# A change to a kernel

A Trainium2 kernel in raw Bass. Each change is traced through the code before it is run; then its result is given, and at the end why.

## The inputs

From the reference program:

~~~python
kernel_name = 'mk_gnn_ffn_d2_gnn_r16_5e4a3f'
~~~

The reference program's inputs, by name, type and shape:

~~~text
x: float32 [3125, 256]
src: int32 [53125]
dst: int32 [53125]
L0_gnn_Wl0: float32 [256, 512]
L0_gnn_bl0: float32 [512]
L0_gnn_Wr0: float32 [256, 512]
L0_gnn_gamma0: float32 [512]
L0_gnn_beta0: float32 [512]
L0_gnn_Wl1: float32 [512, 512]
L0_gnn_bl1: float32 [512]
L0_gnn_Wr1: float32 [512, 512]
L0_gnn_gamma1: float32 [512]
L0_gnn_beta1: float32 [512]
L0_gnn_Wl2: float32 [512, 256]
L0_gnn_bl2: float32 [256]
L0_gnn_Wr2: float32 [512, 256]
L0_gnn_gamma2: float32 [256]
L0_gnn_beta2: float32 [256]
L0_ffn_W_fx: float32 [256, 512]
L0_ffn_b_fx: float32 [512]
L0_ffn_W_x: float32 [256, 512]
L0_ffn_b_x: float32 [512]
L0_ffn_W_slice: float32 [64, 64]
L0_ffn_b_slice: float32 [64]
L0_ffn_W_q: float32 [64, 64]
L0_ffn_W_k: float32 [64, 64]
L0_ffn_W_v: float32 [64, 64]
L0_ffn_W_out: float32 [512, 256]
L0_ffn_b_out: float32 [256]
L0_ffn_temperature: float32 [1, 8, 1, 1]
L1_gnn_W1: float32 [256, 256]
L1_gnn_b1: float32 [256]
L1_gnn_W2: float32 [256, 256]
L1_gnn_b2: float32 [256]
L1_gnn_a: float32 [1]
L1_ffn_Wr: float32 [256, 8]
L1_ffn_br: float32 [8]
L1_ffn_ln_g: float32 [8, 256]
L1_ffn_ln_b: float32 [8, 256]
L1_ffn_W1: float32 [8, 256, 1024]
L1_ffn_b1: float32 [8, 1024]
L1_ffn_W2: float32 [8, 1024, 256]
L1_ffn_b2: float32 [8, 256]
~~~

## The kernel

This version passes the check below. Parts that the changes do not touch are left out, as marked.

~~~python
import concourse.bass as bass
from concourse import mybir
from contextlib import ExitStack, contextmanager
P = 128
N = 3125
EDGES = 53125
F = 256
HID = 512
T = -(-N // P)
TAIL = N - (T - 1) * P
BT = 5
NB = T // BT
BC = BT * P
# ... lines 14 to 30 left out
AHEAD = BT + 3
# ... lines 32 to 53 left out
fp32, fp16, i32, u32 = mybir.dt.float32, mybir.dt.float16, mybir.dt.int32, mybir.dt.uint32
ALU, ACT, AX = mybir.AluOpType, mybir.ActivationFunctionType, mybir.AxisListType
class Order:
    def __init__(self, eng, sem):
        self.eng, self.sem, self.base, self.n, self.turn, self.per = eng, sem, 0, 0, None, 0
    def mark(self, ins):
        ins.then_inc(self.sem, 1)
        self.n += 1
    def settle(self):
        if self.turn is None:
            self.eng.wait_ge(self.sem, self.base + self.n)
        else:
            self.eng.wait_ge(self.sem, self.turn * self.per + (self.base + self.n))
    @contextmanager
    def loop(self, count, per):
        self.base, self.n = self.base + self.n, 0
        with self.eng.Fori(0, count) as i:
            self.turn, self.per = i, per
            yield i
            assert self.n == per, (self.n, per)
        self.base, self.n, self.turn = self.base + count * per, 0, None
    @contextmanager
    def loop_from(self, first, end, per):
        self.base, self.n = self.base + self.n - first * per, 0
        with self.eng.Fori(first, end) as i:
            self.turn, self.per = i, per
            yield i
            assert self.n == per, (self.n, per)
        self.base, self.n, self.turn = self.base + end * per, 0, None
def build(nc, x, src, dst, w, out):
    ctx = ExitStack()
    with ctx:
# ... lines 86 to 91 left out
        def runs(ap, **k):
            return ap.rearrange("p (a b) -> p a b", **k)
# ... lines 94 to 105 left out
        tarena = sb("tarena", [P, 4 * T * P + 2 * T])
        xrows = sb("xrows", [P, T, F])
        wl = sb("wl", [P, 2048])
        wr = sb("wr", [P, 2048])
        feat = sb("feat", [P, 4, BC])
        late = sb("late", [P, T * P])
# ... lines 112 to 115 left out
        ident = sb("ident", [P, P])
        ident16 = sb("ident16", [P, P], fp16)
        ones = sb("ones", [P, P])
# ... lines 119 to 129 left out
        amax = sb("amax", [P, T])
        sc = sb("sc", [P, 8])
# ... lines 132 to 142 left out
        ps = ctx.enter_context(nc.psum_tensor("ps", [P, 8, 512], fp32))
# ... lines 144 to 181 left out
        urow = feat[:, 2:4, :].rearrange("p a b -> p (a b)").rearrange("p (t c) -> p t c", c=F)
# ... lines 183 to 201 left out
        wconv = [wr[:, 1024 + k * 512:1536 + k * 512].rearrange("p (d c) -> p d c", d=2) for k in range(2)]
        bconv = [late[:, k * F:(k + 1) * F] for k in range(2)]
        slope = late[:, 512:513]
        rdeg = late[:, 520:520 + BT]
        rows2 = tarena[:, 0:T * F].rearrange("p (t c) -> p t c", t=T)
        zrows, negrows = (runs(harena[:, T * (F + 2) // 2 + k * BT * F:T * (F + 2) // 2 + (k + 1) * BT * F], a=BT) for k in range(2))
        urows = runs(harena[:, 0:BT * F], a=BT)
        conv_halves = []
        for k in range(2):
            c0 = k * T * (2 * F + 2)
            conv_halves.append((runs(h16[:, c0:c0 + T * (F + 2)], a=T), runs(h16[:, c0 + T * (F + 2):c0 + T * (2 * F + 2)], a=T)))
# ... lines 213 to 218 stand in the diff
        evec = late[:, 768:768 + 96]
        xn = runs(tarena[:, T * F:2 * T * F], a=T)
        hot_lane = runs(tarena[:, 0:2 * T * P], a=2 * T)
        hot_column = harena[:, 0:2 * T * 2 * SC].rearrange("p (j v c) -> p j v c", j=2 * T, v=2)
# ... lines 223 to 225 left out
        xin = [runs(harena[:, 4096 + s * CT * F:4096 + (s + 1) * CT * F], a=CT) for s in range(2)]
        xeT = [runs(harena[:, 5120 + s * 2 * CAP:5120 + (s + 1) * 2 * CAP], a=2) for s in range(2)]
        yrow = [runs(harena[:, 6170 + s * CT * F:6170 + (s + 1) * CT * F], a=CT) for s in range(2)]
# ... lines 229 to 273 left out
        chunk_used = [sem(f"chunk_used{q}") for q in range(NB)]
# ... lines 275 to 277 left out
        sc_col, sc_row, sc_pow, sc_all, sc_ready = map(sem, ("scale_columns", "scale_across", "scale_power", "scale_spread", "scale_ready"))
        ad_turned = [sem(f"ad_turned{s}") for s in range(TURNS)]
        ad_out = [sem(f"ad_stored{s}") for s in range(TURNS)]
        def fresh(tag, *names):
            return [sem(f"{tag}_{n}") for n in names]
# ... lines 283 to 290 left out
        conv = fresh("conv_entry", "rows", "transposed", "copied", "products", "hi", "lo")
        c_bank, c_ones, c_square, c_norm, c_sum, c_deg, c_hi, c_read, c_h, c_x = fresh(
            "conv", "bank_summed", "ones", "squares", "norms", "squares_summed", "degrees", "hi", "sums_read", "hidden", "x")
        r_rows, r_tps, r_tcp, r_lg, r_lgc = fresh("route", "rows", "transposed", "copied", "logits", "logits_copied")
        r_dve, r_pe, r_act, r_const, r_hot = fresh("route", "dve", "pe", "act", "numbers", "one_hots")
        e_xn, xn_stored, r_rank = fresh("expert", "rows", "rows_stored", "ranks")
# ... lines 297 to 300 left out
        e_tps, e_xe, e_hps, e_gelu, e_yps, e_b, e_y = fresh("expert", "transposed", "inputs", "hidden", "gelus", "outputs", "biased", "rows_out")
        moe_stored, y_added, y_used, out_stored = fresh("moe", "stored", "rows_added", "rows_used", "out_stored")
        block = ctx.enter_context(nc.Block())
# ... lines 304 to 310 stand in the diff
            def turn(t, i):
                first(t, i)
                if third_early and (not isinstance(t, int) or t >= 2):
                    third(t - 2, (i - 2) % BT)
                if not isinstance(t, int) or t >= 1:
                    second(t - 1, (i - 1) % BT)
                if not third_early and (not isinstance(t, int) or t >= 2):
                    third(t - 2, (i - 2) % BT)
            for t in range(BT):
                turn(t, t)
            with blocks as b:
                for i in range(BT):
                    turn(b * BT + i, i)
            if third_early:
                third(T - 2, BT - 2)
            second(T - 1, BT - 1)
            if not third_early:
                third(T - 2, BT - 2)
            third(T - 1, BT - 1)
        def nothing(t, i):
# ... lines 331 to 336 stand in the diff
        @block.sync
        def _(sp):
            sp.wait_ge(filled, 2)
# ... lines 340 to 356 left out
            with sp.Fori(0, NG // LOOK - 1) as i:
                for s in range(LOOK):
                    sp.wait_ge(compared, LOOK * i + (s + 1))
                    sp.dma_start(krow[:, s, :], key_rows[bass.ds(i * (LOOK * GE) + (s + LOOK) * GE, GE)].partition_broadcast(P)).then_inc(krow_in[s], 16)
            sp.wait_ge(idx_ready, NG)
            sp.wait_ge(keys_dve, 5)
            def load_chunks(table, b, done):
                for q in range(NB):
                    sp.wait_ge(chunk_used[q], done)
                    sp.dma_start(chunk_flat[q], table[:, bass.ds(b, 1), q * BT * BC:(q + 1) * BT * BC].rearrange("p o e -> p (o e)")).then_inc(chunk_in[q], 16)
# ... lines 367 to 371 left out
            def load_even(n):
                b, q = n // NB, n % NB
                sp.wait_ge(chunk_used[q], b + 1)
# ... lines 375 to 406 left out
            for q in range(NB):
                sp.wait_ge(chunk_used[q], FIRST[3] + 4 * NB + 1)
# ... lines 409 to 441 left out
        def _(pool):
# ... lines 443 to 471 left out
            nc.gpsimd.tensor_copy(ident16[:, :], ident[:, :]).then_inc(consts_ready, 1)
# ... lines 473 to 497 left out
            pool.wait_ge(chunk_used[NB - 1], FIRST[3] + 1)
# ... lines 499 to 505 left out
            for k in range(2):
                pool.dma_start(wconv[k], w[f"L1_gnn_W{k + 1}"].rearrange("(d p) f -> p d f", p=P)).then_inc(late_w, 16)
                pool.dma_start(bconv[k], w[f"L1_gnn_b{k + 1}"].partition_broadcast(P)).then_inc(late_w, 16)
            pool.dma_start(slope, w["L1_gnn_a"].partition_broadcast(P)).then_inc(late_w, 16)
# ... lines 510 to 515 left out
            with pool.Fori(0, NB) as b:
                for i in range(BT):
                    pool.wait_ge(f_sw, b * BT + (i + 1))
                    pool.wait_ge(f_sum, b * BT + (i + 1))
                    pool.nop(nofuse=True)
# ... lines 521 to 533 stand in the diff
            pool.sem_inc(y_used, 2)
            def gather_rows(c):
                for i in range(UNITS_OF[c]):
                    j = UNIT_AT[c] + i
# ... lines 538 to 563 left out
        def _(act):
            def wait(s, value):
                act.wait_ge(s, value)
                if not isinstance(value, int):
                    act.nop(nofuse=True)
# ... lines 569 to 573 left out
            def clear(table, b):
                act.dma_start(table[:, b, :].rearrange("p (k c) -> p k c", c=ZW), zeros16[:, 0:ZW].unsqueeze(1).to_broadcast([P, AROW // ZW, ZW])).then_inc(zeroed, 16)
# ... lines 576 to 588 left out
            def ln_sqrt(k):
                wait(ln_var, k)
                nc.scalar.activation(ln_s[:, :], ln_r[:, :], ACT.Sqrt).then_inc(ln_std, 1)
            def bn_sqrt(k, n):
                wait(ln_var, k)
                nc.scalar.activation(bn_k[:, 1, 0:n], bn_k[:, 0, 0:n], ACT.Sqrt).then_inc(ln_std, 1)
# ... lines 595 to 621 left out
            rows, hi, lo, tps, tcopied, rps, rdone = ent[0]
            hh, _ = halves(F)
# ... lines 624 to 657 left out
            for l in (1, 2):
                rows, hi, lo, tps, tcopied, rps, rdone = ent[l]
                nfo = DIMS[l][1]
                hh, _ = halves(HID)
                wait(bn_done, l)
                wait(sc_ready, l)
                def high_rows(b, tiles):
                    for i in tiles:
                        wait(tps, b * BT + (i + 2))
                        t = bass.ds(b * BT + i, 1)
                        if l == 1:
                            nc.scalar.activation(hh[:, t, :], ps[:, i % 4:i % 4 + 1, :], ACT.Copy, scale=scale_of(1)[:, 0:1]).then_inc(hi, 1)
                        else:
                            nc.scalar.activation(halves(F)[0][:, t, :], ps[:, i % 4:i % 4 + 1, 0:F], ACT.Copy, scale=scale_of(2)[:, 0:1]).then_inc(hi, 1)
# ... lines 672 to 685 left out
                if l == 1:
                    turn_adjacency(0, NB + 3)
                    wait(c_sum, 1)
                    nc.scalar.activation(w3norm, ps[:, 7, SCOL - 1:SCOL], ACT.Sqrt, scale=float(HID)).then_inc(c_norm, 1)
                    turn_adjacency(NB + 3, NB * NB)
                bn_sqrt(2 + l, nfo)
            rows, lo, tps = ent[3]
            wait(bn_done, 3)
            with act.Fori(0, NB) as b:
                wait(tps, b * BT + 1)
                for f in range(2):
                    nc.scalar.activation(feat[:, f, :], tfeat[:, f, nodes(b)], ACT.Relu,
                                         bias=bn_k[:, 3, f:f + 1], scale=bn_k[:, 0, f:f + 1]).then_inc(rows, 1)
# ... lines 699 to 703 left out
            def transposed_copy(b, i, tps, tcp, bank, columns, base=0):
                wait(tps, b * BT + (base + BT + i + 1))
                nc.scalar.activation(columns, ps[:, bank, 0:F].rearrange("p (f c) -> p f c", f=2), ACT.Copy).then_inc(tcp, 1)
            def f_copy(t, i):
                wait(f_tps, t + 1)
                nc.scalar.activation(feat[:, 0:2, i * P:(i + 1) * P], ps[:, 7, 0:F].rearrange("p (f c) -> p f c", f=2), ACT.Copy).then_inc(f_tcp, 1)
            def f_exps(t, i):
                wait(f_sub, t + 2)
                nc.scalar.activation(logit[:, i % 3, :], logit[:, i % 3, :], ACT.Exp).then_inc(f_exp, 1)
            def f_weights(t, i):
# ... lines 714 to 759 stand in the diff
                    wait(ln_var, b * 2 + (NB + 6 + k))
                    nc.scalar.activation(ln_s[:, blk], ln_r[:, blk], ACT.Sqrt).then_inc(ln_std, 1)
                for i in range(BT):
                    transposed_copy(b, i, r_tps, r_tcp, 5 + i % 2, feat[:, 0:2, i * P:(i + 1) * P])
                wait(e_xn, b * BT + BT)
                act.dma_start(xn_rows[bass.ds(b * BC, BC), :].rearrange("(t p) d -> p t d", p=P), xn[:, blk, :]).then_inc(xn_stored, 16)
# ... lines 766 to 768 left out
            nc.scalar.activation(evec, ps[:, 6, 0:96], ACT.Copy).then_inc(r_act, 1)
# ... lines 770 to 781 left out
        def _(dve):
# ... lines 783 to 790 left out
            def step(ins):
                o.mark(ins)
                o.settle()
# ... lines 794 to 815 left out
            def fold_weights():
                dve.wait_ge(fold_in, 16 * 5)
                step(V.tensor_scalar(temp_row, temp_row, 0.1, 5.0, ALU.max, ALU.min))
                V.reciprocal(rtemp[0:1, :], temp_row).then_inc(fold_dve, 1)
                dve.wait_ge(fold_pe, 2)
                V.tensor_copy(wxT.rearrange("p h d -> p (h d)"), ps[0:DH, 0:4, :].rearrange("p k c -> p (k c)")).then_inc(fold_dve, 1)
            def fold_products():
# ... lines 823 to 826 left out
                V.tensor_tensor(bias_raw.rearrange("p (h g) -> p h g", h=HEADS), ps[0:1, 3, :].rearrange("p (h g) -> p h g", h=HEADS),
                                bsl_row.unsqueeze(1).to_broadcast([1, HEADS, G]), ALU.add).then_inc(fold_dve, 1)
                for d in range(2):
                    V.tensor_tensor(wxs[:, d, :].rearrange("p (h g) -> p h g", h=HEADS), ps[:, 1 + d, :].rearrange("p (h g) -> p h g", h=HEADS),
                                    rtemp.unsqueeze(2).to_broadcast([P, HEADS, G]), ALU.mult).then_inc(fold_dve, 1)
# ... lines 832 to 857 left out
            def half_scale(k, cols):
                V.tensor_reduce(scale_of(k)[:, 2:3], amax[:, 0:cols], AX.X, ALU.max).then_inc(sc_col, 1)
                scale_power(k)
                scale_back(k)
            def scale_power(k):
                dve.wait_ge(sc_row, k)
                step(V.tensor_reduce(sc1[:, 0:1], ps[0:1, 7, SCOL:SCOL + P], AX.X, ALU.max))
                step(V.tensor_scalar(sc1[:, 1:2], sc1[:, 0:1], 1e-30, None, ALU.max))
                V.tensor_scalar(sc1[:, 2:3].bitcast(i32), sc1[:, 1:2].bitcast(i32), 0x7F800000, None, ALU.bitwise_and).then_inc(sc_pow, 1)
            def scale_back(k):
                own = scale_of(k)
                dve.wait_ge(sc_all, k)
                step(V.tensor_scalar(own[:, 1:2], ps[:, 7, SCOL + P:SCOL + P + 1], 2.0 ** -13, None, ALU.mult))
                V.reciprocal(own[:, 0:1], own[:, 1:2]).then_inc(sc_ready, 1)
# ... lines 872 to 876 left out
            def block_releases():
                o.mark(V.tensor_copy(row_group, row_group_i))
                for b in range(NB):
                    o.mark(V.scalar_tensor_tensor(out=ejunk[0][0:ER, 0:RW].rearrange("p (a c) -> p a c", a=RQ), in0=eflt[:, 3, :].rearrange("p (a c) -> p a c", a=RQ),
                                                  scalar=float(b), in1=ones[0:ER, :].unsqueeze(1).to_broadcast([ER, RQ, P]), op0=ALU.is_equal, op1=ALU.mult,
                                                  accum_out=in_block[:, b:b + 1]))
# ... lines 883 to 920 left out
            rows, hi, lo, tps, tcopied, rps, rdone = ent[0]
            hh, hl = halves(F)
# ... lines 923 to 936 left out
            for l in range(3):
# ... lines 938 to 952 left out
                def nothing_between(n):
# ... lines 954 to 1042 left out
                V.tensor_tensor(bn_k[:, 3, 0:nfo], vec[l][:, 2, 0:nfo], bn_k[:, 1, 0:nfo], ALU.subtract).then_inc(bn_done, 1)
                if l == 0:
                    rows, hi, lo, tps, tcopied, rps, rdone = ent[1]
                    hh, hl = halves(HID)
                    dve.wait_ge(sc_ready, 1)
                    with dve.Fori(0, NB) as b:
                        for i in range(BT):
                            dve.wait_ge(hi, b * BT + (i + 2))
                            t = bass.ds(b * BT + i, 1)
                            V.scalar_tensor_tensor(out=hl[:, t, :], in0=ps[:, i % 4:i % 4 + 1, :], scalar=scale_of(1)[:, 0:1], in1=hh[:, t, :],
                                                   op0=ALU.mult, op1=ALU.subtract).then_inc(lo, 1)
                elif l == 1:
                    rows, hi, lo, tps, tcopied, rps, rdone = ent[2]
                    hh, hl = halves(F)
                    dve.wait_ge(sc_ready, 2)
                    with dve.Fori(0, NB) as b:
                        for i in range(BT):
                            dve.wait_ge(hi, b * BT + (i + 2))
                            t = bass.ds(b * BT + i, 1)
                            V.scalar_tensor_tensor(out=hl[:, t, :], in0=ps[:, i % 4:i % 4 + 1, 0:F], scalar=scale_of(2)[:, 0:1], in1=hh[:, t, :],
                                                   op0=ALU.mult, op1=ALU.subtract).then_inc(lo, 1)
                else:
                    rows, lo, tps = ent[3]
                    dve.wait_ge(x_in, 48)
                    def add_gnn(t, i):
                        dve.wait_ge(tps, t + 2)
                        r = bass.ds(t, 1)
                        V.tensor_tensor(xrows[:, r, :], ps[:, i % 4:i % 4 + 1, 0:F], xrows[:, r, :], ALU.add).then_inc(lo, 1)
                    def gnn_stats(t, i):
                        dve.wait_ge(lo, t + 2)
# ... lines 1073 to 1077 left out
            dve.sem_inc(c_read, BT)
            dve.sem_inc(conv[5], 1)
# ... lines 1080 to 1082 left out
            dve.wait_ge(chunk_used[NB - 1], FIRST[3] + 1)
            V.memset(zero_row, 0.0).then_inc(f_dve, 1)
            layernorm_stats(5)
            def f_normal(t, i):
                dve.wait_ge(f_used, t + 1)
                normalized(urow[:, i, :], t).then_inc(f_rows, 1)
            def f_shift(t, i):
# ... lines 1090 to 1093 left out
                V.tensor_tensor(logit[:, s, :].rearrange(H8, h=HEADS), logit[:, s, :].rearrange(H8, h=HEADS),
                                hmax[:, s, :].unsqueeze(2).to_broadcast([P, HEADS, G]), ALU.subtract).then_inc(f_sub, 1)
            def f_softmax(t, i):
# ... lines 1097 to 1103 left out
                V.scalar_tensor_tensor(out=sweight[:, s, :].rearrange(H8, h=HEADS), in0=logit[:, s, :].rearrange(H8, h=HEADS),
                                       scalar=rowmask[:, bass.ds(t, 1)], in1=hrec[:, s, :].unsqueeze(2).to_broadcast([P, HEADS, G]),
# ... lines 1106 to 1108 left out
            three_stages(o.loop_from(1, NB, 4 * BT), f_normal, f_shift, f_softmax, third_early=True)
            dve.wait_ge(f_pe, 1)
            step(V.tensor_copy(norm, ps[0:DH, 6, :]))
            V.tensor_copy(tokT, ps[:, 4:6, :]).then_inc(f_dve, 1)
            step(V.tensor_scalar(rnorm, norm, 1e-5, None, ALU.add))
# ... lines 1114 to 1127 stand in the diff
            step(V.tensor_reduce(hmax[0:DH, 0, :], lg4, AX.X, ALU.max))
            V.tensor_tensor(a4, lg4, hmax[0:DH, 0, :].unsqueeze(2).to_broadcast([DH, HEADS, G]), ALU.subtract).then_inc(f_dve, 1)
            dve.wait_ge(f_act, 1)
            step(V.tensor_reduce(hsum[0:DH, 0, :], a4, AX.X, ALU.add))
            step(V.reciprocal(hrec[0:DH, 0, :], hsum[0:DH, 0, :]))
            V.tensor_tensor(a4, a4, hrec[0:DH, 0, :].unsqueeze(2).to_broadcast([DH, HEADS, G]), ALU.mult).then_inc(f_dve, 1)
            dve.wait_ge(f_pe, 5)
            V.tensor_copy(attT, ps[0:DH, 1, :]).then_inc(f_dve, 1)
# ... lines 1136 to 1151 stand in the diff
            def ffn_stats(t):
                dve.wait_ge(f_x, t + 2)
                o.mark(V.bn_stats(ln_st[:, t, :], xrows[:, t, :]))
            def block_variance(b):
                o.settle()
                norm_variance(slice(b * BT, b * BT + BT))
            def block_scale(b):
                tiles = slice(b * BT, b * BT + BT)
                dve.wait_ge(ln_std, 6 + b)
                step(V.reciprocal(ln_r[:, tiles], ln_s[:, tiles]))
# ... lines 1162 to 1174 stand in the diff
                else:
                    dve.wait_ge(chunk_used[NB - 1], b + (FIRST[3] + c * NB + 2))
                step(V.tensor_scalar(rdeg[:, i:i + 1], ps[:, i, F:F + 1], 1.0, None, ALU.max))
            def edge_means(b, c):
                for i in range(BT):
# ... lines 1180 to 1187 stand in the diff
            for r in range(AHEAD):
                add_ffn(r)
                if r >= 1:
                    ffn_stats(r - 1)
# ... lines 1192 to 1198 stand in the diff
                    conv_normal(t, t % BT)
                if r < T:
                    add_ffn(r)
                if r <= T:
                    ffn_stats(r - 1)
# ... lines 1204 to 1240 stand in the diff
                for i in range(BT):
                    t = bass.ds(b * BT + i, 1)
                    o.mark(V.bn_stats(ln_st[:, t, :].rearrange("p o s -> p (o s)"), rows[:, t, :].rearrange("p o c -> p (o c)")))
                o.settle()
                norm_variance(blk)
                dve.wait_ge(ln_std, b * 2 + (NB + 6 + k))
                dve.nop(nofuse=True)
                step(V.reciprocal(ln_r[:, blk], ln_s[:, blk]))
# ... lines 1249 to 1255 left out
            def router_picks(t0, n):
                blk = bass.ds(t0, BT)
# ... lines 1258 to 1267 left out
                V.tensor_tensor(picked[:, blk, :], sel1[:, blk, :], sel2[:, blk, :], ALU.add).then_inc(r_rank, 1)
            def output_block(b):
                blk = bass.ds(b * BT, BT)
# ... lines 1271 to 1277 left out
                V.tensor_tensor(xrows[:, blk, :], xrows[:, blk, :], zrows, ALU.add).then_inc(c_x, 1)
# ... lines 1279 to 1282 left out
                for i in range(BT):
                    dve.wait_ge(r_tps, b * BT + (i + 1))
                    normalized(urow[:, i, :], b * BT + i).then_inc(r_rows, 1)
# ... lines 1286 to 1289 left out
            def expert_inputs(b):
                for i in range(BT):
                    normalized(xn[:, bass.ds(b * BT + i, 1), 0:F].rearrange("p o c -> p (o c)"), b * BT + i, rows2).then_inc(e_xn, 1)
# ... lines 1293 to 1311 left out
            V.tensor_tensor(gate2, top2, top1, ALU.subtract).then_inc(r_dve, 1)
# ... lines 1313 to 1400 left out
            def chunk_out(c, s, unit, k):
                dve.wait_ge(e_yps, c + 3)
                dve.wait_ge(y_used, c + 1)
                rows = yrow[s][:, 0:k, :]
# ... lines 1405 to 1418 left out
        def _(pe):
            M = nc.tensor.matmul
# ... lines 1421 to 1465 left out
            def enter_block(l, b, tile_rows, weights, last=HB):
                rows, _, lo = ent[l][0:3]
# ... lines 1468 to 1481 left out
            rows, hi, lo, tps, tcopied, rps, rdone = ent[0]
# ... lines 1483 to 1494 left out
            def nothing_between(q):
                pass
            def aggregate(l, b, k, width, last=HB, between=nothing_between):
                n = b * PASSES[l] + (FIRST[l] + k)
                hh, hl = halves(width)
                if l == 0:
                    pe.wait_ge(agg[0][2], b * 4 + 1)
                for q in range(NB):
# ... lines 1503 to 1506 left out
                    order = [(s, f) for s in range(BT) for f in range(2)]
# ... lines 1508 to 1542 left out
            def scale_across(k):
                pe.wait_ge(sc_col, k)
                M(ps[0:1, 7, SCOL:SCOL + P], scale_of(k)[:, 2:3], ident[:, :], start=True, stop=True).then_inc(sc_row, 1)
            def scale_spread(k):
                pe.wait_ge(sc_pow, k)
                M(ps[:, 7, SCOL + P:SCOL + P + 1], ones[0:1, :], sc1[:, 2:3], start=True, stop=True).then_inc(sc_all, 1)
            def half_scale(k):
                scale_across(k)
                scale_spread(k)
# ... lines 1552 to 1562 left out
            rows, hi, lo, tps, tcopied, rps, rdone = ent[1]
# ... lines 1564 to 1583 left out
            for b in range(NB):
# ... lines 1585 to 1587 left out
                if b == 1:
                    pe.wait_ge(c_norm, 1)
                mean_products(1, b, 4, 4)
            rows, hi, lo, tps, tcopied, rps, rdone = ent[2]
            pe.wait_ge(agg[1][2], NB * 4 + 1)
            pe.wait_ge(sc_ready, 2)
# ... lines 1594 to 1599 left out
            pe.wait_ge(lo, T + 1)
# ... lines 1601 to 1603 left out
            rows, lo, tps = ent[3]
            pe.wait_ge(agg[2][0], NB * 2 + 2)
            with pe.Fori(0, NB) as b:
                pe.wait_ge(rows, b * 2 + 2)
                for i in range(BT):
                    pe.wait_ge(lo, b * BT + (2 if i == 4 else 1))
                    for f in range(2):
                        ins = nc.tensor.transpose(ps[:, i % 4, f * P:(f + 1) * P], feat[:, f, i * P:(i + 1) * P], ident[:, :])
                    ins.then_inc(tps, 1)
            pe.sem_inc(f_used, BT)
            pe.sem_inc(f_rps, BT)
            pe.sem_inc(conv[1], BT)
# ... lines 1616 to 1618 left out
            pe.wait_ge(lo, T + 1)
            for k in range(2):
                M(ps[:, 4 + k, :], zero_row[:, 0:P], zero_row, start=True, stop=False)
            M(ps[:, 0, :], ones[0:1, :], slice_bias[:, :], start=True, stop=True).then_inc(f_lg, 1)
# ... lines 1623 to 1628 left out
            def f_logits(t, i):
                pe.wait_ge(f_tcp, t + 2)
                pe.wait_ge(f_sub, t + (2 - before(i)))
# ... lines 1632 to 1634 left out
            def f_tokens(t, i):
                pe.wait_ge(f_sw, t + 1)
                pe.wait_ge(f_swc, t + (3 - before(i)))
# ... lines 1638 to 1646 left out
            M(ps[0:DH, 6, :], ones[:, 0:DH], weight_sum, start=True, stop=True).then_inc(f_pe, 1)
# ... lines 1648 to 1650 left out
            pe.wait_ge(f_dve, 2)
            pe.wait_ge(f_swc, T + 2)
            for h in range(HEADS):
                for d in range(2):
# ... lines 1655 to 1668 stand in the diff
            ins.then_inc(f_pe, 1)
            pe.wait_ge(f_dve, 8)
            for h in range(HEADS):
                ins = nc.tensor.transpose(ps[0:DH, 1, head(h)], att[:, head(h)], ident[0:DH, 0:DH])
            ins.then_inc(f_pe, 1)
            pe.wait_ge(f_dve, 9)
            for h in range(HEADS):
                ins = M(ps[0:DH, 2, head(h)], vS[:, head(h)], attT[:, head(h)], start=True, stop=True)
            ins.then_inc(f_pe, 1)
            pe.wait_ge(f_dve, 10)
            for h in range(HEADS):
# ... lines 1680 to 1686 stand in the diff
                for k in range(4):
                    ins = M(ps[:, 4 + t % 2, 0:F], tfeat[:, k, t * P:(t + 1) * P], pmat[:, k, :], start=(k == 0), stop=(k == 3))
                ins.then_inc(f_rps, 1)
            def turned(b, i, rows, tps, tcp, base=0):
                pe.wait_ge(rows, b * BT + (base + i + 1))
                pe.wait_ge(tcp, b * BT + (base + max(i - 1, 0) + 1))
# ... lines 1693 to 1730 stand in the diff
                        if t == 0:
                            pe.wait_ge(c_read, b * BT + (c * T + i + 1))
                        lhs = chunk[q][:, s, i * P:(i + 1) * P]
                        M(ps[:, i, 0:F + 1], lhs, hh[:, t, 0:F + 1], start=(t == 0), stop=False)
                        ins = M(ps[:, i, 0:F], lhs, hl[:, t, :], start=False, stop=(t == T - 1))
# ... lines 1736 to 1750 stand in the diff
                    if i < BT:
                        pe.wait_ge(r_rows, t0 + (i + 1))
                        pe.wait_ge(r_tcp, t0 + (i + 2 - before(i)))
                        for f in range(2):
                            ins = nc.tensor.transpose(ps[:, 5 + i % 2, f * P:(f + 1) * P], urow[:, i, f * P:(f + 1) * P], ident[:, :])
                        ins.then_inc(r_tps, 1)
                    if i >= 1:
                        j = i - 1
                        pe.wait_ge(r_tcp, t0 + (j + 2))
# ... lines 1760 to 1771 left out
            nc.tensor.transpose(ps[:, 6, 0:96], evec_in, ident[0:96, 0:96]).then_inc(r_pe, 1)
# ... lines 1773 to 1775 left out
            M(ps[:, 5, 0:T * EXPERTS], ones[:, :], flat, start=True, stop=True).then_inc(r_pe, 1)
# ... lines 1777 to 1839 left out
~~~

## The check

Each version is built for the chip and then run in the instruction-level simulator with its race detector on. The run must end, and the outputs must be finite and agree with the reference within bounds. A version can fail by a data race, a semaphore race, a deadlock, NaN or inf, wrong values, a read of memory that it has not written, or a refusal by the build. The simulator fills memory that was never written with NaN and refuses most reads of bytes that still belong to an earlier tile. The race detector takes semaphore waits and drains, with what follows from them, as order. Queue order serves between TensorE's matmuls and transposes, except in the row-tile case below; on another engine it does not order a compute instruction's write after an earlier compute instruction's read, whatever the distance. It also counts as data races, when nothing orders them, two engines on one PSUM bank and 32-partition quadrant, reads included; two matmuls from different row tiles of one tiling mode into one bank and quadrant; and two Pool instructions in which different Q7 cores both read or both write the same 16 partitions, the cores being counted from each operand's start partition. A wait on an engine's compute instruction covers its earlier compute instructions. Most reads of SBUF or PSUM bytes last written under another tensor's name are refused, padding included.

## Change 1, to the kernel above

~~~diff
--- before.py
+++ after.py
@@ -213,6 +213,12 @@
         w3square, w3norm = sc[:, 3:4], amax[:, T - 1:T]
         wsquare = late[:, 530:532]
         wnorm = late[:, 532:534]
+        bound = late[:, 534:536]
+        steepest = late[:, 536:537]
+        squares = [late[:, 1024 + k * 512:1536 + k * 512] for k in range(2)]
+        two_scales = sc[:, :].rearrange("p (k c) -> p k c", k=2)
+        zrows_of = {3: zrows, 1: runs(tarena[:, T * F:T * F + BT * F], a=BT)}
+        negrows_of = {3: negrows, 1: runs(tarena[:, T * F + BT * F:T * F + 2 * BT * F], a=BT)}
         wroute = late[:, 600:600 + 2 * EXPERTS].rearrange("p (d e) -> p d e", d=2)
         broute = late[0:1, 616:616 + EXPERTS]
         evec_in = late[0:96, 640:640 + P]
@@ -304,7 +310,7 @@
         def nodes(b):
             return bass.ds(b * BC, BC)
         def scale_of(k):
-            return sc[:, 4:7] if k == 2 else sc[:, 0:3]
+            return sc[:, 4:7] if k in (2, 4) else sc[:, 0:3]
         def two(ap):
             return ap.rearrange("p (h c) -> p h c", h=2)
         def three_stages(blocks, first, second, third, third_early=False):
@@ -331,6 +337,10 @@
             pass
         def before(i):
             return 2 if i >= 1 else 1
+        def turn_out(k, i):
+            return ps[:, i % 2, 0:F] if k == 0 else ps[:, 5, i % 2 * F:(i % 2 + 1) * F]
+        def product_out(k, i):
+            return ps[:, 2 + i % 2, 0:F] if k == 0 else ps[:, 6, i % 2 * F:(i % 2 + 1) * F]
         DIMS = [(2, 4), (4, 4), (4, 2)]
         PASSES = [1, 2, 1]
         FIRST = [0, NB, 3 * NB, 4 * NB]
@@ -521,13 +531,6 @@
                     nc.gpsimd.tensor_tensor(weight_sum, weight_sum, sweight[:, i % 3, :], ALU.add).then_inc(f_sum, 1)
             pool.wait_ge(late_w, 16 * 17)
             nc.gpsimd.tensor_tensor(xrows[:, :, :], xrows[:, :, :], bout.unsqueeze(1).to_broadcast([P, T, F]), ALU.add).then_inc(f_bias, 1)
-            rows, tps = conv[0:2]
-            pool.wait_ge(c_h, NB)
-            with pool.Fori(0, NB) as b:
-                for i in range(BT):
-                    pool.wait_ge(tps, b * BT + (T + i + 1))
-                    pool.nop(nofuse=True)
-                    nc.gpsimd.tensor_copy(urow[:, i:i + 1, :], rows2[:, bass.ds(b * BT + i, 1), :]).then_inc(rows, 1)
             pool.wait_ge(c_x, NB)
             nc.gpsimd.iota(chunk_no_i.rearrange("p (g j) -> p g j", j=TURN), pattern=[[TURN - 1, SINGLES], [1, TURN]], base=0, channel_multiplier=0).then_inc(r_const, 1)
             nc.gpsimd.iota(single_no_i, pattern=[[1, SINGLES]], base=0, channel_multiplier=0).then_inc(r_const, 1)
@@ -714,46 +717,49 @@
                 wait(f_used, t + (BT + 1))
                 nc.scalar.activation(tfeat[:, :, bass.ds(t * P, P)], ps[:, 2 + i % 2, :].rearrange("p (k c) -> p k c", k=4), ACT.Copy).then_inc(f_swc, 1)
             three_stages(act.Fori(1, NB), f_copy, f_exps, f_weights)
-            wait(c_sum, 2)
-            nc.scalar.activation(wnorm, ps[:, 7, 200:202], ACT.Sqrt, scale=float(F)).then_inc(c_norm, 1)
+            wait(c_square, 4)
+            nc.scalar.activation(wnorm, wsquare, ACT.Sqrt, scale=float(F)).then_inc(c_norm, 1)
             wait(f_dve, 7)
             nc.scalar.activation(att, att, ACT.Exp, scale=DH ** -0.5).then_inc(f_act, 1)
             def block_sqrt(b):
                 wait(ln_var, 6 + b)
                 tiles = slice(b * BT, b * BT + BT)
                 nc.scalar.activation(ln_s[:, tiles], ln_r[:, tiles], ACT.Sqrt).then_inc(ln_std, 1)
-            def conv_rows(k):
-                _, tps, tcp, xps, hi, _ = conv
-                def copy(t, i):
-                    wait(tps, t + (k * T + BT + 1))
-                    nc.scalar.activation(feat[:, 0:2, i * P:(i + 1) * P], ps[:, i % 2, 0:F].rearrange("p (f c) -> p f c", f=2), ACT.Copy).then_inc(tcp, 1)
-                def high(t, i):
-                    wait(xps, t + (k * T + 1))
-                    nc.scalar.activation(conv_halves[0][0][:, bass.ds(t, 1), 0:F], ps[:, 2 + i % 2, 0:F].unsqueeze(1), ACT.Copy, scale=sc[:, 0:1]).then_inc(hi, 1)
-                if k == 0:
-                    block_sqrt(0)
-                    wait(sc_ready, 3)
-                    for t in range(T + 1):
-                        if t < T:
-                            copy(t, t % BT)
-                        if t >= 1:
-                            high(t - 1, (t - 1) % BT)
-                        if t % BT == 2 and t // BT + 1 < NB:
-                            block_sqrt(t // BT + 1)
-                else:
-                    wait(sc_ready, 4)
-                    three_stages(act.Fori(1, NB), copy, high, nothing)
-            for c in range(4):
-                if c == 0:
-                    wait(c_ones, 1)
-                if c % 2 == 0:
-                    conv_rows(c // 2)
-                    wait(c_ones, 2)
-                    with act.Fori(0, NB) as b:
-                        for i in range(BT):
-                            wait(c_deg, b * BT + (c // 2 * T + i + 1))
-                            nc.scalar.activation(conv_halves[1][0][:, bass.ds(b * BT + i, 1), 0:F], ps[:, i, 0:F].unsqueeze(1),
-                                                 ACT.Copy, scale=rdeg[:, i:i + 1]).then_inc(c_hi, 1)
+            _, c_tps, c_tcp, c_xps, c_high, _ = conv
+            def conv_copy(t, i, k):
+                wait(c_tps, t + (k * T + BT + 1))
+                nc.scalar.activation(feat[:, 0:2, i * P:(i + 1) * P], turn_out(k, i).rearrange("p (f c) -> p f c", f=2), ACT.Copy).then_inc(c_tcp, 1)
+            def conv_high(t, i, k):
+                wait(c_xps, t + (k * T + 1))
+                nc.scalar.activation(conv_halves[0][0][:, bass.ds(t, 1), 0:F], product_out(k, i).unsqueeze(1), ACT.Copy, scale=scale_of(3 + k)[:, 0:1]).then_inc(c_high, 1)
+            def second_entry(t0):
+                for i in range(BT + 2):
+                    if i < BT:
+                        conv_copy(t0 + i, i, 1)
+                    if i >= 2:
+                        conv_high(t0 + (i - 2), i - 2, 1)
+            def edge_high(c):
+                wait(c_ones, 2)
+                with act.Fori(0, NB) as b:
+                    for i in range(BT):
+                        wait(c_deg, b * BT + (c // 2 * T + i + 1))
+                        nc.scalar.activation(conv_halves[1][0][:, bass.ds(b * BT + i, 1), 0:F], ps[:, i, 0:F].unsqueeze(1),
+                                             ACT.Copy, scale=rdeg[:, i:i + 1]).then_inc(c_hi, 1)
+            wait(c_ones, 1)
+            block_sqrt(0)
+            wait(sc_ready, 3)
+            for t in range(T + 1):
+                if t < T:
+                    conv_copy(t, t % BT, 0)
+                if t >= 1:
+                    conv_high(t - 1, (t - 1) % BT, 0)
+                if t % BT == 2 and t // BT + 1 < NB:
+                    block_sqrt(t // BT + 1)
+            edge_high(0)
+            with act.Fori(1, NB) as b:
+                second_entry(b * BT - BT)
+            second_entry(T - BT)
+            edge_high(2)
             with act.Fori(0, NB) as b:
                 blk = bass.ds(b * BT, BT)
                 for k in range(2):
@@ -1114,14 +1120,18 @@
             step(V.reciprocal(rnorm, rnorm))
             dve.wait_ge(late_w, 16 * 17)
             for k in range(2):
-                V.scalar_tensor_tensor(out=late[:, 1024:1536], in0=wr[:, 1024 + k * 512:1536 + k * 512], scalar=1.0, in1=wr[:, 1024 + k * 512:1536 + k * 512],
-                                       op0=ALU.mult, op1=ALU.mult, accum_out=wsquare[:, k:k + 1]).then_inc(c_square, 1)
-                dve.wait_ge(c_square, k + 2)
+                matrix = wr[:, 1024 + k * 512:1536 + k * 512]
+                V.tensor_tensor(squares[k], matrix, matrix, ALU.mult).then_inc(c_square, 1)
+            o.mark(V.tensor_reduce(bound[:, 1:2], bconv[0], AX.X, ALU.max, apply_absolute_value=True))
+            step(V.scalar_tensor_tensor(out=steepest, in0=slope, scalar=-1.0, in1=slope, op0=ALU.mult, op1=ALU.max))
+            o.mark(V.tensor_scalar(steepest, steepest, 1.0, None, ALU.max))
             dve.wait_ge(f_pe, 2)
             V.tensor_tensor(slT, ps[0:DH, 0, :], rnorm, ALU.mult).then_inc(f_dve, 1)
             dve.wait_ge(f_pe, 3)
             for k, part in enumerate((qT, kT, vS)):
                 V.tensor_copy(part, ps[0:DH, 1 + k, :]).then_inc(f_dve, 1)
+            dve.wait_ge(c_sum, 2)
+            V.tensor_reduce(wsquare, ps[:, 4, :].rearrange("p (k c) -> p k c", k=2), AX.X, ALU.max).then_inc(c_square, 1)
             dve.wait_ge(f_pe, 4)
             lg4 = ps[0:DH, 0, :].rearrange(H8, h=HEADS)
             a4 = att.rearrange(H8, h=HEADS)
@@ -1136,16 +1146,19 @@
             dve.wait_ge(f_pe, 6)
             V.tensor_copy(outT, ps[0:DH, 2, :]).then_inc(f_dve, 1)
             dve.wait_ge(c_norm, 2)
-            step(V.tensor_copy(amax[:, 0:1], wnorm[:, 0:1]))
-            V.tensor_reduce(scale_of(3)[:, 2:3], amax[:, 0:1], AX.X, ALU.max).then_inc(sc_col, 1)
+            o.mark(V.tensor_copy(bound[:, 0:1], wnorm[:, 0:1]))
+            step(V.tensor_tensor(bound[:, 1:2], bound[:, 1:2], wnorm[:, 0:1], ALU.add))
+            step(V.tensor_scalar(bound[:, 1:2], bound[:, 1:2], steepest, wnorm[:, 1:2], ALU.mult, ALU.mult))
+            step(V.tensor_scalar(bound, bound, 1e-30, None, ALU.max))
+            step(V.tensor_scalar(bound.bitcast(i32), bound.bitcast(i32), 0x7F800000, None, ALU.bitwise_and))
+            step(V.tensor_scalar(two_scales[:, :, 1], bound, 2.0 ** -13, None, ALU.mult))
+            V.reciprocal(two_scales[:, :, 0], two_scales[:, :, 1]).then_inc(sc_ready, 1)
             dve.wait_ge(f_pe, 7)
             for k in range(2):
                 half = slice(k * DH, (k + 1) * DH)
                 V.tensor_copy(pmat[half, :, :].rearrange("p k o -> p (k o)"), ps[half, 3 + 2 * k:5 + 2 * k, :].rearrange("p k c -> p (k c)")).then_inc(f_dve, 1)
-            scale_power(3)
             V.memset(conv_halves[0][0][:, :, F:F + 2], 1.0).then_inc(c_ones, 1)
             dve.wait_ge(f_bias, 1)
-            scale_back(3)
             def add_ffn(t):
                 dve.wait_ge(f_rps, t + (BT + 1))
                 V.tensor_tensor(xrows[:, t, :], ps[:, 4 + t % 2, 0:F], xrows[:, t, :], ALU.add).then_inc(f_x, 1)
@@ -1162,13 +1175,11 @@
             def conv_normal(t, i):
                 dve.wait_ge(conv[1], t + 1)
                 normalized(urow[:, i, :], t).then_inc(conv[0], 1)
-            def conv_low(k):
+            def conv_low(t, i, k):
                 hh, hl = conv_halves[0]
-                def low(t, i):
-                    dve.wait_ge(conv[4], t + (k * T + 1))
-                    V.scalar_tensor_tensor(out=hl[:, bass.ds(t, 1), :], in0=ps[:, 2 + i % 2, 0:F].unsqueeze(1), scalar=sc[:, 0:1],
-                                           in1=hh[:, bass.ds(t, 1), 0:F], op0=ALU.mult, op1=ALU.subtract).then_inc(conv[5], 1)
-                return low
+                dve.wait_ge(conv[4], t + (k * T + 1))
+                V.scalar_tensor_tensor(out=hl[:, bass.ds(t, 1), :], in0=product_out(k, i).unsqueeze(1), scalar=scale_of(3 + k)[:, 0:1],
+                                       in1=hh[:, bass.ds(t, 1), 0:F], op0=ALU.mult, op1=ALU.subtract).then_inc(conv[5], 1)
             def edge_degree(b, c, i):
                 if i < BT - 1:
                     dve.wait_ge(c_bank, b * (BT - 1) + (c * NB * (BT - 1) + i + 1))
@@ -1180,8 +1191,8 @@
                     r = rdeg[:, i:i + 1]
                     edge_degree(b, c, i)
                     step(V.reciprocal(r, r))
-                    step(V.tensor_scalar(r, r, sc[:, 1:2], None, ALU.mult))
-                    V.scalar_tensor_tensor(out=zrows[:, i, :], in0=ps[:, i, 0:F], scalar=r, in1=bconv[0] if c == 1 else urows[:, i, :],
+                    step(V.tensor_scalar(r, r, scale_of(3 + c // 2)[:, 1:2], None, ALU.mult))
+                    V.scalar_tensor_tensor(out=zrows_of[c][:, i, :], in0=ps[:, i, 0:F], scalar=r, in1=bconv[0] if c == 1 else urows[:, i, :],
                                            op0=ALU.mult, op1=ALU.add).then_inc(c_read, 1)
                 dve.wait_ge(c_read, b * BT + (c * T + 2 * BT))
             dve.wait_ge(sc_ready, 3)
@@ -1192,7 +1203,6 @@
                 if r == BT:
                     block_variance(0)
             block_scale(0)
-            first_low = conv_low(0)
             for t in range(T + 2):
                 r = t + AHEAD
                 if t < T:
@@ -1204,37 +1214,35 @@
                     if r % BT == 0:
                         block_variance(r // BT - 1)
                 if t >= 2:
-                    first_low(t - 2, (t - 2) % BT)
+                    conv_low(t - 2, (t - 2) % BT, 0)
                 if t % BT == BT - 2 and t // BT + 1 < NB:
                     block_scale(t // BT + 1)
             V.memset(conv_halves[1][0][:, :, F:F + 2], 1.0).then_inc(c_ones, 1)
-            for c in range(4):
-                if c == 2:
-                    o.settle()
-                    step(V.tensor_scalar(amax[:, :], amax[:, :], wnorm[:, 1:2], None, ALU.mult))
-                    half_scale(4, T)
-                    dve.wait_ge(sc_ready, 4)
-                    three_stages(dve.Fori(1, NB), nothing, nothing, conv_low(1))
-                if c == 3:
-                    break
-                with o.loop(NB, (BT, 3 * BT + 2, BT)[c]) as b:
-                    blk = bass.ds(b * BT, BT)
-                    if c % 2 == 0:
-                        hh, hl = conv_halves[1]
-                        for i in range(BT):
-                            edge_degree(b, c, i)
-                            dve.nop(nofuse=True)
-                            V.reciprocal(rdeg[:, i:i + 1], rdeg[:, i:i + 1]).then_inc(c_deg, 1)
-                            dve.wait_ge(c_hi, b * BT + (c // 2 * T + i + 1))
-                            t = bass.ds(b * BT + i, 1)
-                            V.scalar_tensor_tensor(out=hl[:, t, :], in0=ps[:, i, 0:F].unsqueeze(1), scalar=rdeg[:, i:i + 1], in1=hh[:, t, 0:F],
-                                                   op0=ALU.mult, op1=ALU.subtract).then_inc(c_read, 1)
-                    else:
-                        edge_means(b, c)
-                        step(V.tensor_scalar(negrows, zrows, 0.0, slope, ALU.min, ALU.mult))
-                        V.scalar_tensor_tensor(out=rows2[:, blk, :], in0=zrows, scalar=0.0, in1=negrows, op0=ALU.max, op1=ALU.add).then_inc(c_h, 1)
-                        dve.wait_ge(c_h, b + 1)
-                        o.mark(V.tensor_reduce(amax[:, blk], rows2[:, blk, :], AX.X, ALU.max, apply_absolute_value=True))
+            def edges_out(c):
+                hh, hl = conv_halves[1]
+                with o.loop(NB, BT) as b:
+                    for i in range(BT):
+                        edge_degree(b, c, i)
+                        dve.nop(nofuse=True)
+                        V.reciprocal(rdeg[:, i:i + 1], rdeg[:, i:i + 1]).then_inc(c_deg, 1)
+                        dve.wait_ge(c_hi, b * BT + (c // 2 * T + i + 1))
+                        t = bass.ds(b * BT + i, 1)
+                        V.scalar_tensor_tensor(out=hl[:, t, :], in0=ps[:, i, 0:F].unsqueeze(1), scalar=rdeg[:, i:i + 1], in1=hh[:, t, 0:F],
+                                               op0=ALU.mult, op1=ALU.subtract).then_inc(c_read, 1)
+            def hidden_block(b):
+                edge_means(b, 1)
+                step(V.tensor_scalar(negrows_of[1], zrows_of[1], 0.0, slope, ALU.min, ALU.mult))
+                V.scalar_tensor_tensor(out=urow, in0=zrows_of[1], scalar=0.0, in1=negrows_of[1], op0=ALU.max, op1=ALU.add).then_inc(c_h, 1)
+            def second_entry(t0):
+                for i in range(BT):
+                    conv_low(t0 + i, i, 1)
+            edges_out(0)
+            hidden_block(0)
+            with o.loop_from(1, NB, 3 * BT + 1) as b:
+                second_entry(b * BT - BT)
+                hidden_block(b)
+            second_entry(T - BT)
+            edges_out(2)
             def block_norm(b, rows, k):
                 blk = bass.ds(b * BT, BT)
                 dve.nop(nofuse=True)
@@ -1655,14 +1663,17 @@
                     M(ps[0:DH, 0, head(h)], wfx[:, d, head(h)], tokT[:, d, head(h)], start=(d == 0), stop=False)
                 ins = M(ps[0:DH, 0, head(h)], bfx[:, head(h)], norm[0:1, head(h)], start=False, stop=True)
             ins.then_inc(f_pe, 1)
-            pe.wait_ge(c_square, 3)
-            M(ps[:, 7, 200:202], ones[:, :], wsquare, start=True, stop=True).then_inc(c_sum, 1)
             pe.wait_ge(f_dve, 3)
             for k in range(2):
                 M(ps[0:DH, 1 + k, :], wqkv[:, k, :], slT, start=True, stop=True)
             for h in range(HEADS):
                 ins = M(ps[0:DH, 3, head(h)], slT[:, head(h)], wqkv[:, 2, :], start=True, stop=True)
             ins.then_inc(f_pe, 1)
+            pe.wait_ge(c_square, 3)
+            for k in range(2):
+                for d in range(2):
+                    ins = M(ps[:, 4, k * F:(k + 1) * F], ones[:, :], squares[k][:, d * F:(d + 1) * F], start=(d == 0), stop=(d == 1))
+            ins.then_inc(c_sum, 1)
             pe.wait_ge(f_dve, 6)
             for h in range(HEADS):
                 ins = M(ps[0:DH, 0, head(h)], qT[:, head(h)], kT[:, head(h)], start=True, stop=True)
@@ -1680,7 +1691,6 @@
                 c = (h // 2) * F
                 ins = M(ps[:, 3 + 2 * (h % 2) + c // 512, c % 512:c % 512 + F], outT[:, (h // 2) * P:(h // 2 + 1) * P], wout[:, h, :], start=True, stop=True)
             ins.then_inc(f_pe, 1)
-            scale_across(3)
             pe.wait_ge(f_dve, 12)
             def ffn_rows(t):
                 pe.wait_ge(f_x, max(t, 1))
@@ -1693,38 +1703,47 @@
                 for f in range(2):
                     ins = nc.tensor.transpose(ps[:, i % 2, f * P:(f + 1) * P], urow[:, i, f * P:(f + 1) * P], ident[:, :])
                 ins.then_inc(tps, 1)
-            def conv_rows(k):
-                rows, tps, tcp, xps, _, lo = conv
-                def turn(t, i):
-                    pe.wait_ge(rows, t + (k * T + 1))
-                    pe.wait_ge(tcp, t + (k * T + 2 - before(i)))
-                    for f in range(2):
-                        ins = nc.tensor.transpose(ps[:, i % 2, f * P:(f + 1) * P], urow[:, i, f * P:(f + 1) * P], ident[:, :])
-                    ins.then_inc(tps, 1)
-                def product(t, i):
-                    pe.wait_ge(tcp, t + (k * T + 2))
-                    pe.wait_ge(lo, t + (k * T + 2 - before(i)))
-                    for d in range(2):
-                        ins = M(ps[:, 2 + i % 2, 0:F], feat[:, d, i * P:(i + 1) * P], wconv[k][:, d, :], start=(d == 0), stop=(d == 1))
-                    ins.then_inc(xps, 1)
-                if k == 0:
-                    for r in range(AHEAD):
-                        ffn_rows(r)
-                        if r == 0:
-                            scale_spread(3)
-                    for t in range(T + 1):
-                        if t < T:
-                            turn(t, t % BT)
-                        if t + AHEAD < T:
-                            ffn_rows(t + AHEAD)
-                        if t >= 1:
-                            product(t - 1, (t - 1) % BT)
-                else:
-                    three_stages(pe.Fori(1, NB), turn, product, nothing)
-            def conv_sums(b, c):
+            c_rows, c_tps, c_tcp, c_xps, _, c_low = conv
+            def conv_turn(t, i, k):
+                pe.wait_ge(c_tcp, t + (k * T + 2 - before(i)))
+                for f in range(2):
+                    ins = nc.tensor.transpose(turn_out(k, i)[:, f * P:(f + 1) * P], urow[:, i, f * P:(f + 1) * P], ident[:, :])
+                ins.then_inc(c_tps, 1)
+            def conv_product(t, i, k):
+                pe.wait_ge(c_tcp, t + (k * T + 2))
+                pe.wait_ge(c_low, t + (k * T + 2 - before(i)))
+                for d in range(2):
+                    ins = M(product_out(k, i), feat[:, d, i * P:(i + 1) * P], wconv[k][:, d, :], start=(d == 0), stop=(d == 1))
+                ins.then_inc(c_xps, 1)
+            for r in range(AHEAD):
+                ffn_rows(r)
+            for t in range(T + 1):
+                if t < T:
+                    pe.wait_ge(c_rows, t + 1)
+                    conv_turn(t, t % BT, 0)
+                if t + AHEAD < T:
+                    ffn_rows(t + AHEAD)
+                if t >= 1:
+                    conv_product(t - 1, (t - 1) % BT, 0)
+            pe.wait_ge(c_low, T + 1)
+            def second_entry(b, t0):
+                def step(i):
+                    if i < BT:
+                        conv_turn(t0 + i, i, 1)
+                    if i >= 2:
+                        conv_product(t0 + (i - 2), i - 2, 1)
+                def between(q):
+                    if q == 0:
+                        pe.wait_ge(c_h, b + 1)
+                    for i in ((0, 1), (2, 3), (4, 5), (6,), ())[q]:
+                        step(i)
+                return between
+            def conv_sums(b, c, between=nothing_between):
                 hh, hl = conv_halves[c % 2]
                 for q in range(NB):
                     pe.wait_ge(chunk_in[q], b * 16 + 16 * (FIRST[3] + c * NB + 1))
+                    if c == 2 and isinstance(b, int):
+                        pe.wait_ge(c_low, T + (q * BT + BT + 1))
                     order = [(s, i) for s in range(BT) for i in range(BT)]
                     for s, i in (sorted(order, key=lambda si: si[1]) if q in (0, NB - 1) else order):
                         t = q * BT + s
@@ -1736,15 +1755,15 @@
                         if t == T - 1 and i < BT - 1:
                             ins.then_inc(c_bank, 1)
                     ins.then_inc(chunk_used[q], 1)
-            for c in range(4):
-                if c % 2 == 0:
-                    if c == 2:
-                        half_scale(4)
-                    conv_rows(c // 2)
-                    pe.wait_ge(conv[5], (c // 2 + 1) * T + 1)
-                if c < 3:
-                    with pe.Fori(0, NB) as b:
-                        conv_sums(b, c)
+                    between(q)
+            with pe.Fori(0, NB) as b:
+                conv_sums(b, 0)
+            conv_sums(0, 1)
+            with pe.Fori(1, NB) as b:
+                conv_sums(b, 1, second_entry(b - 1, b * BT - BT))
+            conv_sums(0, 2, second_entry(NB - 1, T - BT))
+            with pe.Fori(1, NB) as b:
+                conv_sums(b, 2)
             pe.wait_ge(late_w, 16 * 17)
             def route(t0, n):
                 for i in range(BT + 1):
~~~

### Trace

1. Hunks in order.
- Names: `bound` late 534:536, `steepest` late 536, `squares` late 1024:2048, `two_scales` over `sc`, `zrows_of`/`negrows_of` with key 1 in `tarena`.
- `scale_of(4)` becomes sc 4:7.
- `turn_out`/`product_out`: for k=0 banks 0,1 and 2,3; for k=1 halves of bank 5 and halves of bank 6.
- Pool loses its copy of `rows2` to `urow`.
- ACT: `wnorm` from `wsquare`; `conv_copy`, `conv_high`, `second_entry`, `edge_high`.
- DVE: squares, bound, steepest, `wsquare` reduced from bank 4, both scales under one `sc_ready`; `conv_low(t, i, k)`; `edge_means` targets; loops restructured into `edges_out`, `hidden_block`, `second_entry`.
- PE: column sums into bank 4, `scale_across`/`scale_spread` for 3 and 4 gone, `conv_turn`/`conv_product`, second entry woven into `conv_sums`.

2. Semaphore `c_square`. The old code waited `k + 2` after each increment, so it stood at 1. Two `tensor_tensor` raise it to 3, which PE awaits; the reduce, gated by `dve.wait_ge(c_sum, 2)`, makes 4, which ACT awaits. `c_sum` stood at 1 and becomes 2. ACT then brings `c_norm` to 2 and DVE waits 2. PE issues the sums before `pe.wait_ge(f_dve, 6)`, and DVE issues the squares before `dve.wait_ge(f_pe, 2)`, so no circle forms.

3. Bank 4 for the sums. Its last reader is `V.tensor_copy(tokT, ps[:, 4:6, :])`, f_dve 2, which PE awaited. The group k=0 ends before k=1's `start=True` clears bits, so no sum is lost. The next writer of bank 4 is the `pmat` product after `pe.wait_ge(f_dve, 10)`, and that DVE increment follows the reduce in DVE order. The bank is safe here.

4. Values. `wconv` is [d, c] per partition, so ones times squares over d=0,1 gives column square sums; the maximum times F under the root bounds one product. The second bound is (first + max|b1|) times max(|slope|,1) times `wnorm[:,1]`. Masking to a power of two and 2^-13 keep scaled values under 2^14, inside fp16. `two_scales[:, :, 1]` is sc 1 and 5, `[:, :, 0]` sc 0 and 4, matching `scale_of(3)` and `scale_of(4)`; sc 3 is untouched. The dependent DVE steps are settled between. Who else uses late 1536:2048 stands in left-out lines.

5. Assertions of `Order`. `edges_out`: one `step` per `edge_degree`, 5 per trip, equal to BT. The loop from 1: three steps times 5, plus one for `negrows_of`, is 16 = 3*BT+1; `conv_low` marks nothing. Both hold.

6. Progress of the woven loop. PE trip b=1 waits `c_h` ≥ 1, given by `hidden_block(0)`; DVE's trip 1 begins with `second_entry(0)`, needing ACT highs, needing PE products in the same trip. The last, inside `conv_sums(0, 2, ...)`, has `between(0..3)` before the sums of each next q need `c_low`: q=0 waits T+6, i.e. 5 lows of k=1 plus the seed, done in trip 1. q=4 waits T+26, and products 20..24 are issued by q=3. No deadlock appears.

7. Seed of `c_tcp`. It stands in a left-out line, but the value follows: the k=0 product of t=24 waits `c_tcp` ≥ 26 with only 25 copies by then, and this also held in the passing version, so a seed of at least 1 exists.

8. Slots of the first entry, k=0. Turn t with i≥1 waits `c_tcp` ≥ t, meaning copies 0..t-2 are done with seed 1. Copy t-1 may still run, but it reads bank (i-1)%2 while PE writes bank i%2: two banks. At i=0 the previous i was 4, the same parity, and `before(0)` is 1, so copy t-1 is awaited. Separate banks make this safe.

9. The same waits for k=1. Do they keep PE and ACT off one bank? `turn_out(1, i)` is `ps[:, 5, i % 2 * F:(i % 2 + 1) * F]`: both parities lie in bank 5. Trip b=1, t0=0, q=0: `for i in ((0, 1), ...)[q]: step(i)` issues turn 0 then turn 1.
- Turn 0 waits `c_tcp` ≥ 0+25+2-1 = 26, transposes into bank 5 columns 0:256, then increments `c_tps`.
- ACT `conv_copy(0, 0, 1)` waits `c_tps` ≥ 0+25+5+1 = 31, exactly turn 0 (seed 5, 25 earlier), and reads bank 5 columns 0:256 on all partitions.
- Turn 1 waits `c_tcp` ≥ 1+25+2-2 = 26, already met by the first entry's copies plus the seed. It writes bank 5 columns 256:512 on all partitions.
Nothing makes turn 1 wait for copy 0, and copy 0 waits only for turn 0. The Trainium skill's PSUM page says a TensorE write and a ScalarE read of one bank and quadrant collide even at disjoint columns; a guard must be by bank and quadrant.

10. Could another wait order them? `conv_turn` has no other wait, and the `c_h` wait comes before turn 0. Copy 0 is ahead of `conv_high(0)` in ACT's order, but turn 1 takes no wait on either. The pair stays unordered.

11. Middle and last trips. For b=3, t0=10, turn 12 waits `c_tcp` ≥ 37, copies up to 10 of k=1; copy 11 may be reading bank 5. The last call with t0=20 has the same form.

12. Bank 6 repeats it. Product 1 waits `c_low` ≥ 26 and `c_tcp` ≥ 28, neither of which requires high 0 or low 0 of k=1, while ACT `conv_high(0, 0, 1)` reads columns 0:256 of bank 6. Further, ACT high 1 waits only for `c_xps`, while DVE low 0 may still read the other half: two readers on one bank, also counted.

13. Pool's removed copy: `c_rows` is now awaited only for k=0, and k=1's `urow` is filled by `hidden_block`, covered by `c_h`. Its rewriting in the next trip follows `conv_low` of all five tiles, hence their turns. That buffer is in order.

14. Weighing: scales, counts, assertions and progress hold on the printed lines. The unordered bank 5 pair, PE's turn 1 against ACT's copy 0, exists on every schedule and is met at the first woven trip; bank 6 follows. The forecast is a data race by PSUM bank conflict, before any wrong value is compared.

Verdict before the run: it fails with a data race (chance of passing: 4 in 100).

### Result

The version failed with a data race.

~~~text
PsumBankConflict: PSUM bank conflict (core 0): Activation READ(ps) and the earlier PE WRITE(ps) both use PSUM bank 5, partitions 0-31, and nothing orders them: the earlier instruction is PE instruction #7243 and engine Activation is only synchronized with PE instructions through #7241.
Prior Instruction I-13846 :  PE Matmult out=[dt.float32@ps_set+2944:[[4096, 128], [1, 128]]] in=[dt.float32@ident_set:[[128, 128], [1, 128]], dt.float32@feat_set+1664:[[2560, 128], [1, 128]]] start_tensor_calc=True stop_tensor_calc=True is_transpose=True tile_size=(128, 128) tile_position=(0, 0)  update:S[conv_entry_transposed]++1
Current Instruction I-4034 : ACT Activation out=[dt.float32@feat_set:[[2560, 128], [640, 2], [1, 128]]] in=[dt.float32@ps_set+2560:[[4096, 128], [1, 256]], 0, 1, 0] func=ActivationFunctionType.Copy  update:S[conv_entry_copied]++1
~~~

## Trying a fix

Steps 9 and 12 found it: the message pairs turn 1, writing `ps_set+2944`, with `conv_copy` reading `ps_set+2560`, both in bank 5. For `k == 1`, `c_tcp` and `c_low` must each release the shared bank at every parity.

~~~diff
--- before.py
+++ after.py
@@ -1706,5 +1706,5 @@
             c_rows, c_tps, c_tcp, c_xps, _, c_low = conv
             def conv_turn(t, i, k):
-                pe.wait_ge(c_tcp, t + (k * T + 2 - before(i)))
+                pe.wait_ge(c_tcp, t + (k * T + 2 - (1 if k == 1 else before(i))))
                 for f in range(2):
                     ins = nc.tensor.transpose(turn_out(k, i)[:, f * P:(f + 1) * P], urow[:, i, f * P:(f + 1) * P], ident[:, :])
@@ -1712,5 +1712,5 @@
             def conv_product(t, i, k):
                 pe.wait_ge(c_tcp, t + (k * T + 2))
-                pe.wait_ge(c_low, t + (k * T + 2 - before(i)))
+                pe.wait_ge(c_low, t + (k * T + 2 - (1 if k == 1 else before(i))))
                 for d in range(2):
                     ins = M(product_out(k, i), feat[:, d, i * P:(i + 1) * P], wconv[k][:, d, :], start=(d == 0), stop=(d == 1))
~~~

Turn t now awaits copy t-1, and product t awaits low t-1, which follows high t-1, so each of banks 5 and 6 has one user at a time. High t also follows low t-1 through PE. In the woven order, product 1 needs low 0, whose high 0 needs only product 0 and copy 2, already fed. No deadlock appears; left-out uses of `late` 1024:2048 and of `tarena` remain the main risk. Chance of passing: 82 in 100.

The patched version passed the check.

The passing run shows no conflict left in bank 5 or bank 6 once both waits ask for one more for i ≥ 1. The conflict in bank 6 is read from the code, since no message named it, and neither wait was tested alone; the patched version was not run on a chip. The patch cures the fault and adds no order that the shared banks do not need. It gives up, for k=1, turn t beside copy t-1 and product t beside high t-1 or low t-1. The column halves stay but no longer buy an overlap. The likely risks in left-out uses of `late` and `tarena` did not show.

## Why change 1 failed

The rule is that two engines may not use one PSUM bank and quadrant unordered, whatever the columns. `2 - before(i)` lets the previous slot's reader still run for i ≥ 1. Before the change, `ps[:, i % 2, 0:F]` and `ps[:, 2 + i % 2, 0:F]` served k=1 too, so that reader was in another bank.

The Trainium skill's PSUM page reports error 1004 and wrong read data when two engines overlap on one bank and quadrant, disjoint columns included. A chip run would be exposed to that whenever the two overlap in time (not run).

The trace in hindsight. The forecast of a data race was right, and step 9 decided it. Step 7 inferred the `c_tcp` seed from a left-out line; the results fit a seed of 1. Step 4 left other users of late 1536:2048 open; the patched version passed with `squares` in place, so no conflict showed there.

Step 12's second fault, in bank 6, was not reported. Its counts hold: `c_low` 26 and `c_tcp` 28 leave high 0 and low 0 free to run beside product 1. In the patched version product 1 waits `c_low` 27, which is low 0, and high 1 follows low 0 through that product.

To carry over. When a double buffer shrinks from two PSUM banks to two column halves of one bank on the same partitions, recount the wait of each writer and each reader: a wait that lets another engine still read or write the previous slot is safe only where the two slots lie in different banks or different quadrants.
